# A change to a kernel

A Trainium2 kernel in raw Bass. Each change is traced through the code before it is run; then its result is given, and at the end why.

## The inputs

From the reference program:

~~~python
kernel_name = 'mk_decoder_preln_d1_seqx_r8_92bb44'
~~~

The reference program's inputs, by name, type and shape:

~~~text
x: float32 [8, 256, 256]
ctx_1024: float32 [8, 64, 128]
mask_BxS2_bf1: bool [8, 64]
L0_attn_weight_qkv: float32 [3072, 256]
L0_attn_weight_proj: float32 [256, 2048]
L0_xattn_Wq: float32 [256, 2048]
L0_xattn_Wk: float32 [128, 1024]
L0_xattn_Wv: float32 [128, 1024]
L0_xattn_Wo: float32 [2048, 256]
L0_ffn_gate_kernel: float32 [256, 8]
L0_ffn_w0_kernel: float32 [8, 256, 512]
L0_ffn_w1_kernel: float32 [8, 256, 512]
L0_ffn_wo_kernel: float32 [8, 512, 256]
~~~

## The kernel

This version passes the check below. Parts that the changes do not touch are left out, as marked.

~~~python
import math
from contextlib import ExitStack
import concourse.bass as bass
from concourse import mybir
F32 = mybir.dt.float32
F32R = mybir.dt.float32r
BF16 = mybir.dt.bfloat16
I32 = mybir.dt.int32
U8 = mybir.dt.uint8
ALU = mybir.AluOpType
ACT = mybir.ActivationFunctionType
AX_X = mybir.AxisListType.X
P = 128
# ... lines 14 to 24 left out
def mm3(pe, out, lhsT, rhs, first, last):
    pe.matmul(out, lhsT.hi, rhs.hi, start=first, stop=False, skip_group_check=True)
    pe.matmul(out, lhsT.hi, rhs.lo, start=False, stop=False, skip_group_check=True)
    return pe.matmul(out, lhsT.lo, rhs.hi, start=False, stop=last, skip_group_check=True)
class Common:
    pass
class Banks:
    def __init__(self):
        self.uses, self.at = {}, {}
    def use(self, bank, name):
        order = self.uses.setdefault(bank, [])
        order.append(name)
        self.at[name] = (bank, len(order))
    def bank(self, name):
        return self.at[name][0]
    def count(self, name):
        return self.at[name][1]
def self_attention(nc, cm, w_qkv, w_proj):
    S, HID, NT, D, HC = cm.S, cm.HID, cm.NT, P, cm.HC
    NH = w_proj.shape[1]
    NKV = (w_qkv.shape[2] // D - NH) // 2
    QPG = NH // NKV
    PAIRS, TP, TT = cm.PAIRS, cm.TP, cm.TT
    SCALE = float(D) ** -0.5
    UNITS = 2 * NH
    GROUPS = UNITS // QPG
# ... lines 51 to 54 left out
    x_all, ident, bank = cm.x_all, cm.ident, cm.bank
    hole, wide, high_end = cm.Room(cm, "a", cm.Z_AT, cm.KEEP_AT), cm.Room(cm, "a", cm.W_AT + 16384, cm.WO_AT), \
        cm.Room(cm, "a", cm.WO_AT + 4096, cm.END)
# ... lines 58 to 70 left out
    WqkvT = wide.split("WqkvT", [P, HC, (NH + 2 * NKV) * D])
    WprojT = wide.split("WprojT", [P, NH, HID])
# ... lines 73 to 75 left out
    stage = cm.Room(cm, "a", high_end.at, cm.END).tile("stage", [P, 6, 1024])
    v = high_end.split("v", [P, TT, NKV * D])
    oT = high_end.split("oT", [P, QPG, 2, P])
    xnT = high_end.split("xnT", [P, HC, TP])
# ... lines 80 to 86 left out
    part = {n: WqkvT[:, :, at] for n, at in zip(("k", "q0", "v", "q1", "q2", "q3"), qkv)}
    part.update({"p%d" % i: WprojT[:, at, :] for i, at in enumerate(proj)})
    view = {n: w_qkv[:, :, at] for n, at in zip(("k", "q0", "v", "q1", "q2", "q3"), qkv)}
    view.update({"p%d" % i: w_proj[:, at, :] for i, at in enumerate(proj)})
    slots = [stage[:, i, :] for i in range(6)] + \
            [cm.WqT[:].rearrange("p h k -> p (h k)")[:, i * 1024:(i + 1) * 1024] for i in range(4)]
    staged = {n: slots[i].rearrange("p (a b) -> p a b", a=part[n].hi.shape[1]) for i, n in enumerate(PIECES)}
    split_at = {0: "q1", 3: "p0", 5: "q2", 9: "p1", 13: "q3", 17: "p2", 21: "p3"}
    full = {n: sem("full_" + n) for n in ("q", "t", "s0", "s1", "o0", "o1", "y0")}
# ... lines 96 to 106 left out
    first = [(("xt", 0, 0), "q"), (("xt", 0, 1), "t"), (("k", 0, 0), "o0"), (("q", 0, 0, 0), "o1"),
             (("q", 0, 0, 1), "y0"), (("q", 0, 0, 2), "q")]
# ... lines 109 to 174 left out
    with nc.Block() as block:
        @block.sync
        def _(sp):
            sp.dma_start(x_all[:, 0:TT, :], x_v[:, 0:TT, :]).then_inc(x_loaded, 16)
            for n in PIECES:
                sp.dma_start(staged[n], view[n]).then_inc(w_loaded[n], 16)
            sp.dma_start(x_all[:, TT:, :], x_v[:, TT:, :]).then_inc(x_rest_loaded, 16)
            sp.wait_ge(w_lo, len(PIECES))
            cm.load_cross_inputs(sp)
            sp.wait_ge(nobody_made, 2)
            sp.dma_start(cm.slots.rearrange("(n p) r -> p n r", p=P),
                         nobody[:].unsqueeze(1).to_broadcast([P, cm.slots.shape[0] // P, cm.ROW]))\
                .then_inc(cm.cleared, 16)
            sp.dma_start(cm.out[NT * P:, :], nobody[:, 0:HID]).then_inc(cm.cleared, 16)
            last = ("xt", PAIRS - 1, 1)
            sp.wait_ge(full[banks.bank(last)], banks.count(last))
            cm.load_cross_keys(sp)
        @block.gpsimd
        def _(pool):
# ... lines 194 to 206 left out
            pool.iota(nobody[:, HID:HID + 1].bitcast(I32), pattern=[[0, 1]], base=NT * P, channel_multiplier=1)\
# ... lines 208 to 213 left out
            for s in range(2, ALL + 2):
                u = s - 2
                pool.wait_ge(rinv_ready, u + 1)
                for i, (a, b) in enumerate(((0, P), (P, CW))):
# ... lines 218 to 223 left out
        def _(act):
            def high(name):
# ... lines 226 to 230 left out
                act.wait_ge(full[n], banks.count(name))
# ... lines 232 to 235 left out
            def exponential(u):
                act.wait_ge(masked_ready, 2 * (u + 1))
                if u >= 3:
                    act.wait_ge(full["t"], banks.count(("t", u - 3)))
                for i, (a, b) in enumerate(((0, P), (P, CW))):
# ... lines 241 to 249 left out
            for name, _ in first[3:]:
# ... lines 251 to 267 left out
        def _(dve):
# ... lines 269 to 314 left out
            for name, _ in first[3:]:
                low(name)
            dve.wait_ge(mask_made, 3)
            for s in range(STEPS):
# ... lines 319 to 323 left out
                if s < ALL:
                    n = banks.bank(("s", s))
                    dve.wait_ge(full[n], banks.count(("s", s)))
                    for i, (a, b) in enumerate(((0, P), (P, CW))):
# ... lines 328 to 354 left out
        def _(pe):
# ... lines 356 to 367 left out
            def fill(name):
# ... lines 369 to 375 left out
                elif what == "v":
                    t = name[2]
                    for c in range(HC):
                        ins = mm3(pe, bank[n][:], xnT[:, c, t * P:(t + 1) * P], WqkvT[:, c, V_AT:Q_AT],
                                  c == 0, c == HC - 1)
                else:
                    col = K_AT + name[2] * D if what == "k" else Q_AT + (QPG * name[2] + name[3]) * D
                    for c in range(HC):
                        ins = mm3(pe, bank[n][:], WqkvT[:, c, col:col + D], xnT[:, c, :], c == 0, c == HC - 1)
                ins.then_inc(full[n], 1)
            def scores(u):
# ... lines 387 to 394 left out
                mm3(pe, bank[n][:, P:CW], qT[:, i, b * S + P:b * S + S], kT[:, g, b * S:b * S + S],
                    True, True).then_inc(full[n], 1)
            def transposes(u):
# ... lines 398 to 401 left out
                ins.then_inc(full["t"], 1)
            def values(G):
                p, g, b, _ = unit(G * QPG)
# ... lines 405 to 410 left out
                mm3(pe, bank["o0"][:], vg[:, 2 * b, :], pT[:, 0, :, :].view("p h q -> p (h q)"), True, True)\
                    .then_inc(full["o0"], 1)
                wait_free(("o", G, 1))
                mm3(pe, bank["o1"][:], vg[:, 2 * b, :], pT[:, 1, :, :].view("p h q -> p (h q)"), True, False)
                mm3(pe, bank["o1"][:], vg[:, 2 * b + 1, :], pT[:, 2, :, :].view("p h q -> p (h q)"), False, True)\
                    .then_inc(full["o1"], 1)
            def project(G, i):
                p, g, b, _ = unit(G * QPG)
# ... lines 419 to 425 left out
                for t in range(2):
                    ins = mm3(pe, y[:, t * HID:(t + 1) * HID], oT[:, i, t, :], WprojT[:, h, :],
# ... lines 428 to 439 left out
            for name, _ in first[3:]:
# ... lines 441 to 467 left out
class Order:
    def __init__(self):
        self.at, self.last, self.counts = {}, {}, {}
    def use(self, bank, name, who):
        full, half, free = self.counts.get(bank, (0, 0, 0))
        self.counts[bank] = (full + 1, half + (who == "both"), free + (who != ""))
        self.at[name] = (bank, who, self.counts[bank], self.last.get(bank))
        self.last[bank] = name
    def bank(self, name):
        return self.at[name][0]
    def who(self, name):
        return self.at[name][1]
    def full(self, name):
        return self.at[name][2][0]
# ... lines 482 to 493 left out
def cross_and_experts(nc, cm, mask, Wq, Wk, Wv, Wo, gate, w0, w1, we):
    HID, NT, HC, PAIRS, TP, TT, S = cm.HID, cm.NT, cm.HC, cm.PAIRS, cm.TP, cm.TT, cm.S
    D = P
# ... lines 497 to 503 left out
    NM = NH // 4 * HC
    x_all, ident, bank, slots, out = cm.x_all, cm.ident, cm.bank, cm.slots, cm.out
# ... lines 506 to 508 left out
    ROW = cm.ROW
    ID, WEIGHT = HID, HID + 1
# ... lines 511 to 517 left out
    GROUPS = [(p * TT, TT) for p in range(PAIRS - 1)] + [(NT - TT, TT // 2), (NT - TT // 2, TT // 2)]
    GL = len(GROUPS) - 1
    group_of = {first + i: g for g, (first, n) in enumerate(GROUPS) for i in range(n)}
    def sem(name):
        return cm.sems.enter_context(nc.semaphore("b_" + name))
    def room(at, end):
        return cm.Room(cm, "b", at, end)
    w_room = room(cm.W_AT + 16384, cm.WO_AT)
    wo = w_room.tile("wo", [P, NH, HID])
    VWs = w_room.split("VWs", [P, NG, 2 * HID])
    M = w_room.split("M", [P, HC, 2, NH, S2])
    VW = w_room.split("VW", [P, NG, 2, HID])
    wo_room = room(cm.WO_AT + 4096, cm.PT_HI_AT)
# ... lines 531 to 533 left out
    xnT = wo_room.split("xnT", [P, HC, TP])
    pT_lo = wo_room.tile("pT_lo", [P, 2, NJ, P], F32R)
    pT = Split(room(cm.PT_HI_AT, cm.XN_AT).tile("pT_hi", [P, 2, NJ, P], F32R), pT_lo)
    xn = room(cm.XN_AT, cm.PROB_AT).tile("xn", [P, TT, HID])
    prob = room(cm.PROB_AT, cm.END).tile("prob", [P, 2, NH * S2])
    early = room(cm.PROB_AT, cm.END)
    keep = early.tile("keep", [P, PAIRS * KP])
    share = early.tile("share", [P, P])
    small = room(cm.SMALL_AT, cm.W_AT)
    bias_at = small.at
    bias = small.tile("bias", [P, PAIRS * KP], F32R)
    share_r = small.tile("share_r", [P, P], F32R)
    rowmax = small.tile("rowmax", [P, 2, NH])
    rowsum = small.tile("rowsum", [P, 2, NH])
    rinv = small.tile("rinv", [P, 2, NH])
    ln_stats = small.tile("ln_stats", [P, TT, 6])
    ln_mv = small.tile("ln_mv", [P, TT, 2])
    ln_var = small.tile("ln_var", [P, TT])
    ln_rstd = small.tile("ln_rstd", [P, TT])
    minus_half = small.tile("minus_half", [P, TT])
    g_stats = small.tile("g_stats", [P, TT, 6])
    g_mv = small.tile("g_mv", [P, TT, 2])
    g_var = small.tile("g_var", [P, TT])
    g_rstd = small.tile("g_rstd", [P, TT])
    g_shift = small.tile("g_shift", [P, TT])
    gate_w = small.tile("gate", [P, HC, E])
    experts = small.tile("experts", [P, TT, E])
    onehot = small.tile("onehot", [P, 2, TT, E])
    taken = small.tile("taken", [P, NT, E], BF16)
    sofar = small.tile("sofar", [P, E], BF16)
    sums = small.tile("sums", [P, E])
    earlier = small.tile("earlier", [P, P], BF16)
    ones = small.tile("ones", [P, P], BF16)
    top = small.tile("top", [P, 2, TT])
    chosen = small.tile("chosen", [P, TT])
    gap = small.tile("gap", [P, TT])
    gap_plus = small.tile("gap_plus", [P, TT])
    second = small.tile("second", [P, TT])
    pos = small.tile("pos", [P, 2, TT])
    pos_i = small.tile("pos_i", [P, len(GROUPS), 2, TT], I32)
    small = room(max(cm.KEEP_AT, small.at), cm.W_AT)
    logits = small.tile("logits", [P, TT, E])
    work = small.tile("work", [P, TT, E])
    pair_bytes = TT * HID * 4
    packed_bytes = TT * ROW * 4
    zone_z = room(cm.Z_AT, cm.SMALL_AT).tile("packed_z", [P, TT, ROW])
    zone_x = room(0, packed_bytes).tile("packed_x", [P, TT, ROW])
    zone_y = room(packed_bytes, 2 * packed_bytes).tile("packed_y", [P, TT, ROW])
# ... lines 582 to 590 stand in the diff
    before = late.tile("before", [P, E, E])
    tiles_cmp = late.tile("tiles_cmp", [P, E, NT])
    tile_sums = late.tile("tile_sums", [P, E, E])
    tiles = late.tile("tiles", [P, E])
    start_of = late.tile("start_of", [P, E])
    end_of = late.tile("end_of", [P, E])
    base = late.tile("base", [P, E])
    table = room(cm.X_AT + 2 * pair_bytes, cm.X_AT + 3 * pair_bytes)
    begun = table.tile("begun", [P, TILES, E])
    passed = table.tile("passed", [P, TILES, E])
    place = table.tile("place", [P, TILES, E])
    late = room(bias_at, bias_at + 2048)
    expert_of = late.tile("expert_of", [P, TILES], I32)
    row_of = late.tile("row_of", [P, TILES], I32)
    expert_f = late.tile("expert_f", [P, TILES])
    row_f = late.tile("row_f", [P, TILES])
    W_all = room(cm.W_AT, cm.WO_AT).tile("W", [P, 2 * E, 2, HC * MLP], F32R)
    W = Split(W_all[:, :, 0, :], W_all[:, :, 1, :])
    We = room(cm.WO_AT, cm.PT_HI_AT).tile("We", [P, E, MC, HID])
    rows = room(cm.Z_AT, cm.SMALL_AT).tile("rows", [P, ROWBUFS, ROW])
    loop = room(cm.PT_HI_AT, cm.XN_AT)
    xT = loop.split("xT", [P, 2, HC, P])
    y = loop.tile("y", [P, 2, HID])
    interT = room(cm.PROB_AT + 4096, cm.END).tile("interT", [P, 2, MC, P])
    loop = room(cm.X_AT, cm.IDENT_AT)
    sil = loop.tile("sil", [P, 2, MLP])
    inter = loop.tile("inter", [P, 2, MLP])
    full = {n: sem("full_" + n) for n in bank}
    half = {n: sem("half_" + n) for n in bank if n != "y0"}
    free = {n: sem("free_" + n) for n in bank if n != "y0"}
    wo_loaded, wv_loaded, gate_loaded = sem("wo_loaded"), sem("wv_loaded"), sem("gate_loaded")
    consts = sem("consts")
    mask_ready, share_ready = sem("mask_ready"), sem("share_ready")
    ctx_masked = sem("ctx_masked")
    stats_done, var_ready, rstd_ready, xn_ready = sem("stats_done"), sem("var_ready"), sem("rstd_ready"), sem("xn_ready")
    max_ready, shifted, exp_done = sem("max_ready"), sem("shifted"), sem("exp_done")
    sum_ready, rinv_ready, prob_ready = sem("sum_ready"), sem("rinv_ready"), sem("prob_ready")
    VW_moved = [sem("VW_moved0"), sem("VW_moved1")]
    y_done = full["y0"]
    y_added = sem("y_added")
    g_stats_done, g_var_ready, g_rstd_ready = sem("g_stats_done"), sem("g_var_ready"), sem("g_rstd_ready")
    g_shift_ready, rows_packed, rows_again = sem("g_shift_ready"), sem("rows_packed"), sem("rows_again")
    x_stored, ids_ready = sem("x_stored"), sem("ids_ready")
    routed, taken_ready, gap_ready, gap_exp = sem("routed"), sem("taken_ready"), sem("gap_ready"), sem("gap_exp")
    first_weight, second_weight, pos_ready = sem("first_weight"), sem("second_weight"), sem("pos_ready")
    sofar_ready = sem("sofar_ready")
    scattered = [sem("scattered%d" % g) for g in range(len(GROUPS))]
# ... lines 638 to 646 left out
    start = [("k", 0, 0), ("k", 0, 1), ("v", 0, 0), ("v", 0, 1)] + [("m", 0, i) for i in range(NM)] + \
            [("xt", 0, c) for c in range(HC)] + [("vw", 0, g) for g in range(NG)]
    def fills_at(p, t, part):
        fills = []
        if p + 1 < PAIRS:
            fills = [(name[0], p + 1) + name[1:] for name in {
                (0, 0): [("k", 0)], (0, 1): [("k", 1)], (1, 0): [("v", 0)], (1, 1): [("v", 1)],
                (2, 0): [("vw", g) for g in range(3)], (2, 1): [("vw", g) for g in range(3, NG)],
                (3, 0): [("xt", c) for c in range(HC)] + [("m", i) for i in range(3)],
                (3, 1): [("m", i) for i in range(3, NM)]}[t, part]]
        if 1 <= p < PAIRS and t == 2:
            fills = [("rt", p - 1, c) for c in range(HC)] + fills if part == 0 else fills + [("gate", p - 1, 0)]
        if 2 <= p < PAIRS and (t, part) == (0, 1):
            fills = fills + [("rank", p - 2, 0)]
        if (p, t, part) == (PAIRS - 1, 3, 0):
            fills = fills + [("rank", GL - 2, 0)]
        if (p, t) == (PAIRS, 0):
            fills = [("rt", GL - 1, 0)] if part == 0 else [("gate", GL - 1, 0)]
        if (p, t) == (PAIRS, 1):
            fills = [("rank", GL - 1, 0)] if part == 0 else \
                [("rt", GL, 0), ("gate", GL, 0), ("rank", GL, 0), ("count", GL, 0)]
        return fills
    def packs_at(p, t):
        return p - 1 if 1 <= p < PAIRS and t == 1 else GL - 1 if (p, t) == (PAIRS - 1, 3) else None
    def picks_at(p, t):
        if 1 <= p < PAIRS - 1 and t == 3:
            return p - 1
        return {(PAIRS - 1, 2): GL - 2, (PAIRS, 0): GL - 1}.get((p, t))
    def places_at(p, t):
        if 2 <= p < PAIRS and t == 0:
            return p - 2
        return GL - 2 if (p, t) == (PAIRS - 1, 3) else None
    def second_at(p, t):
        return p - 2 if 2 <= p < PAIRS and t == 1 else None
    def again_by(g):
        return sum(n for (_, n), (_, b) in zip(GROUPS[:g + 1], packed) if b is not None)
# ... lines 683 to 687 left out
    READER = {"k": "act", "v": "act", "rt": "act", "gate": "act", "rank": "dve", "count": "dve"}
    order = Order()
    def use_fill(name, banks, i):
        order.use(banks[i % len(banks)], name, READER.get(name[0], "both"))
    for i, name in enumerate(start):
        use_fill(name, ("q", "t", "s0", "s1", "o0", "o1", "y1"), i)
    for p, t in SLOTS:
        if p < PAIRS:
            for j in range(2):
                order.use((("q", "t"), ("s0", "s1"))[t % 2][j], ("s", p, t, j), "")
        if earlier_tile(p, t, 2):
            order.use("y0", ("y",) + tuple(earlier_tile(p, t, 2)), "")
        for i, name in enumerate(fills_at(p, t, 0) + fills_at(p, t, 1)):
            use_fill(name, ROT[t % 2], i)
        if earlier_tile(p, t, 1):
            for j in range(2):
                order.use(("o0", "o1")[j], ("t",) + tuple(earlier_tile(p, t, 1)) + (j,), "both")
    def dst_of(name):
        what, i = name[0], name[2]
        b = bank[order.bank(name)][:]
# ... lines 708 to 711 left out
        if what == "m":
            h, c = 4 * (i // HC), i % HC
# ... lines 714 to 720 left out
        n = GROUPS[g][1]
        if what == "rt":
            if n < TT:
                return rowsT[g][:].rearrange("p c n -> p (c n)"), b
            return rowsT[g][:, i, :], b
        if what == "gate":
            return logits[:, 0:n, :], b[:, 0:n * E].rearrange("p (t e) -> p t e", e=E)
    def count(q, j, c=0):
        return j + c if q is None else q * UNROLL + (j + c)
    def wait(eng, sem, q, j, c):
        if q is not None or j + c > 0:
            eng.wait_ge(sem, count(q, j, c))
    def wait_added(eng, q, j, c):
        if q is not None:
            eng.wait_ge(row_added, q * 16 * UNROLL + 16 * (j + c))
        elif j + c > 0:
            eng.wait_ge(row_added, 16 * (j + c))
    def all_tiles(eng, run):
        for j in range(PEEL):
            run(None, j)
        with eng.Fori(0, (TILES - PEEL - UNROLL) // UNROLL) as q:
            for j in range(PEEL, PEEL + UNROLL):
                run(q, j)
        for j in range(TILES - UNROLL, TILES):
            run(None, j)
    with nc.Block() as block:
        @block.sync
        def _(sp):
            sp.dma_start(wv[:], Wv).then_inc(wv_loaded, 16)
            sp.dma_start(wo[:], Wo.rearrange("(h p) n -> p h n", p=P)).then_inc(wo_loaded, 16)
            sp.dma_start(gate_w[:], gate.rearrange("(c p) e -> p c e", p=P)).then_inc(gate_loaded, 16)
            def move(p, b):
                for src, dst in ((VWs.hi, VW.hi), (VWs.lo, VW.lo)):
                    for h in range(2):
                        sp.dma_start(dst[h * S2:(h + 1) * S2, :, b, :].bitcast(F32),
                                     src[b * S2:(b + 1) * S2, :, h * HID:(h + 1) * HID].bitcast(F32))\
                            .then_inc(VW_moved[b], 16)
            def store_x(g):
                first, n = GROUPS[g]
                sp.wait_ge(y_added, first + n)
                if g > 0:
                    sp.wait_ge(x_stored, 16 * g)
                sp.dma_start(out[first * P:(first + n) * P, :].rearrange("(t p) k -> p t k", p=P),
                             x_all[:, first:first + n, :]).then_inc(x_stored, 16)
            for p in range(PAIRS):
                for g in range(NG):
                    at = ("vw", p, g)
                    sp.wait_ge(free[order.bank(at)], order.free(at))
                for b in range(2):
                    if p > 0:
                        sp.wait_ge(y_done, TT * (p - 1) + 2 * b + 2)
                    move(p, b)
                if p > 0:
# ... lines 774 to 779 stand in the diff
            def load_rows(q, j):
                wait_added(sp, q, j, 1 - ROWBUFS)
                at = sp.value_load(row_of[0:1, bass.ds(count(q, j), 1)], min_val=0, max_val=EMPTY)
                sp.dma_start(rows[:, j % ROWBUFS, :], slots[bass.ds(at, P), :]).then_inc(rows_loaded[j % ROWBUFS], 16)
            all_tiles(sp, load_rows)
            sp.wait_ge(row_added, 16 * TILES)
        @block.gpsimd
        def _(pool):
            pool.memset(minus_half[:], -0.5).then_inc(consts, 1)
            pool.memset(share[:], 1.0 / P).then_inc(consts, 1)
            pool.wait_ge(consts, 2)
            def power(p):
                pool.wait_ge(var_ready, p + 1)
                pool.tensor_tensor(ln_rstd[:], ln_var[:], minus_half[:], ALU.pow).then_inc(rstd_ready, 1)
            def group_power(g):
                n = GROUPS[g][1]
                if g > 0:
                    pool.wait_ge(rows_packed, sum(m for _, m in GROUPS[:g]))
                pool.wait_ge(g_var_ready, g + 1)
                pool.tensor_tensor(g_rstd[:, 0:n], g_var[:, 0:n], minus_half[:, 0:n], ALU.pow).then_inc(g_rstd_ready, 1)
            def ids(g):
                first, n = GROUPS[g]
                if g == 0:
                    pool.wait_ge(cm.cleared, 32)
                if g == 1:
                    pool.wait_ge(full[order.bank(("gate", 0, 0))], order.full(("gate", 0, 0)))
                if g == 2:
                    pool.wait_ge(scattered[0], 16 * 2 * TT)
                    pool.wait_ge(full[order.bank(("gate", 1, 0))], order.full(("gate", 1, 0)))
# ... lines 809 to 816 stand in the diff
                                  channel_multiplier=1).then_inc(ids_ready, 1)
            ids_by = [sum((a is not None) + (b is not None) for a, b in packed[:g + 1]) for g in range(len(GROUPS))]
            def scatter(g, k):
                first, n = GROUPS[g]
                if k == 0:
                    pool.wait_ge(pos_ready, g + 1)
                    pool.wait_ge(ids_ready, ids_by[g])
                    pool.wait_ge(first_weight, g + 1)
                    pool.wait_ge(rows_packed, first + n)
                else:
                    pool.wait_ge(second_weight, g + 1)
                    if packed[g][1] is not None:
                        pool.wait_ge(rows_again, again_by(g))
                rows_of = packed[g][k] if packed[g][k] is not None else packed[g][0]
                for t in range(n):
                    pool.indirect_dma_start(slots[:, :], bass.IndirectOffsetOnAxis(pos_i[:, g, k, t:t + 1], 0),
                                            rows_of[:, t, :], None).then_inc(scattered[g], 16)
            power(0)
            pool.memset(ones[:], 1.0).then_inc(consts, 1)
            for e in range(E):
                pool.memset(experts[:, :, e:e + 1], float(e)).then_inc(consts, 1)
            pool.wait_ge(consts, E + 3)
            pool.affine_select(earlier[:], ones[:], pattern=[[1, P]], base=-1, channel_multiplier=-1,
                               compare_op=ALU.is_ge, fill=0.0).then_inc(consts, 1)
            ids(0)
            for p, t in SLOTS:
                q = p * TT + t
                if (p, t) == (2, 0):
                    ids(1)
                if (p, t) == (3, 0):
                    ids(2)
                if (p, t) == (3, 1):
                    group_power(2)
                    pool.iota(before[:], pattern=[[1, E], [-1, E]], base=0, channel_multiplier=0,
                              allow_small_or_imprecise_dtypes=True).then_inc(late_consts, 1)
                    pool.iota(numbers[:], pattern=[[1, TILES]], base=0, channel_multiplier=0,
                              allow_small_or_imprecise_dtypes=True).then_inc(late_consts, 1)
                    pool.iota(steps_of[:], pattern=[[0, E], [P, NT]], base=0, channel_multiplier=0,
                              allow_small_or_imprecise_dtypes=True).then_inc(late_consts, 1)
                    pool.wait_ge(late_consts, 3)
                    pool.memset(steps_of[:, :, 0:1], -1.0).then_inc(late_consts, 1)
                elif packs_at(p, t) is not None:
                    if packs_at(p, t) == GL - 1:
                        ids(GL - 1)
                    group_power(packs_at(p, t))
                if p < PAIRS:
                    pool.wait_ge(rinv_ready, q + 1)
                    pr = prob[:, t % 2, :].rearrange("p (h s) -> p h s", s=S2)
                    pool.tensor_tensor(pr, pr, rinv[:, t % 2, :].unsqueeze(2).to_broadcast([P, NH, S2]), ALU.mult)\
                        .then_inc(prob_ready, 1)
                if t == 1 and p + 1 < PAIRS:
                    power(p + 1)
                if places_at(p, t) is not None:
                    scatter(places_at(p, t), 0)
                    if packed[places_at(p, t)][1] is not None:
                        scatter(places_at(p, t), 1)
                if second_at(p, t) is not None:
                    scatter(second_at(p, t), 1)
            ids(GL)
            group_power(GL)
            for g in (GL - 1, GL):
                for k in range(2):
                    scatter(g, k)
            pool.wait_ge(x_stored, 16 * len(GROUPS))
            for j in range(TILES):
                pool.wait_ge(y_copied, j + 1)
                wait_added(pool, None, j, 0)
                pool.indirect_dma_start(out[:, :],
                                        bass.IndirectOffsetOnAxis(rows[:, j % ROWBUFS, ID:ID + 1].bitcast(I32), 0),
                                        y[:, j % 2, :], None, compute_op=ALU.add).then_inc(row_added, 16)
        @block.scalar
        def _(act):
            def high(name):
                n, who = order.bank(name), order.who(name)
                if who == "dve":
                    return
                dst, src = dst_of(name)
# ... lines 894 to 903 stand in the diff
                act.activation(dst.hi if who == "both" else dst, src, ACT.Copy)\
                    .then_inc(half[n] if who == "both" else free[n], 1)
            def pack(g):
                first, n = GROUPS[g]
                if g == 0:
                    act.wait_ge(cm.cleared, 32)
                if g == 2:
                    act.wait_ge(scattered[0], 16 * 2 * TT)
                if g == 3:
                    act.wait_ge(scattered[1], 16 * 2 * TT)
                act.wait_ge(g_shift_ready, g + 1)
                for rows_of, done in zip(packed[g], (rows_packed, rows_again)):
                    if rows_of is not None:
                        for i in range(n):
                            act.activation(rows_of[:, i, 0:HID], x_all[:, first + i, :], ACT.Identity,
                                           scale=g_rstd[:, i:i + 1], bias=g_shift[:, i:i + 1]).then_inc(done, 1)
            def pack_again(g):
                first, n = GROUPS[g]
                for i in range(n):
                    act.wait_ge(rows_packed, first + i + 1)
                    act.activation(packed[g][1][:, i, 0:HID], packed[g][0][:, i, 0:HID], ACT.Copy).then_inc(rows_again, 1)
            def exp_gap(g):
                n = GROUPS[g][1]
                act.wait_ge(gap_ready, g + 1)
                act.activation(gap[:, 0:n], gap[:, 0:n], ACT.Exp).then_inc(gap_exp, 1)
            def load_w(e):
                for half_of, w in enumerate((w0, w1)):
                    act.dma_start(W.lo[:, 2 * e + half_of, :].bitcast(F32).rearrange("p (c n) -> p c n", c=HC),
                                  w[e].rearrange("(c p) n -> p c n", p=P)).then_inc(w_loaded[e], 16)
            def load_we(e):
                act.dma_start(We[:, e, :, :], we[e].rearrange("(c p) n -> p c n", p=P)).then_inc(we_loaded, 16)
            def split_hi(*of):
                for i in of:
                    act.wait_ge(w_loaded[i // 2], 32)
                    act.activation(W.hi[:, i, :], W.lo[:, i, :].bitcast(F32), ACT.Copy).then_inc(w_hi, 1)
            def tile_highs(p, t):
                if earlier_tile(p, t, 1):
                    for j in range(2):
                        high(("t",) + tuple(earlier_tile(p, t, 1)) + (j,))
            act.wait_ge(consts, 2)
            act.activation(share_r[:], share[:], ACT.Copy).then_inc(share_ready, 1)
            for name in start:
                high(name)
            for p, t in SLOTS:
                if p < PAIRS:
                    act.wait_ge(shifted, 2 * (p * TT + t + 1))
# ... lines 950 to 961 left out
                if (p, t) == (PAIRS, 1):
                    exp_gap(GL - 1)
# ... lines 964 to 967 left out
                    pack_again(GL)
# ... lines 969 to 986 left out
            exp_gap(GL)
# ... lines 988 to 1003 left out
            def copy_hi(q, j):
                act.wait_ge(xt_full, count(q, j, 1))
                act.activation(xT.hi[:, j % 2, :, :].rearrange("p c n -> p (c n)"), bank[XT_BANK][:, 0:HC * P],
# ... lines 1007 to 1010 left out
        def _(dve):
            step = Steps()
            def low(name):
                n = order.bank(name)
                if order.who(name) == "both":
# ... lines 1016 to 1019 left out
                    dve.wait_ge(half[n], order.half(name))
# ... lines 1021 to 1026 left out
            def tile(p, t):
                return x_all[:, p * TT + t, :]
# ... lines 1029 to 1042 left out
            def softmax_shift(p, t):
                q, heads = p * TT + t, NH // 2
                for j in range(2):
                    n = order.bank(("s", p, t, j))
                    dve.wait_ge(full[n], order.full(("s", p, t, j)))
# ... lines 1048 to 1050 left out
                if earlier_tile(p, t, 2):
                    for j in range(2):
                        at = ("t",) + tuple(earlier_tile(p, t, 2)) + (j,)
                        dve.wait_ge(full[order.bank(at)], order.full(at))
                for j in range(2):
                    n = order.bank(("s", p, t, j))
# ... lines 1057 to 1069 left out
            def residual(p, t):
                n = order.bank(("y", p, t))
                dve.wait_ge(full[n], order.full(("y", p, t)))
                dve.tensor_tensor(tile(p, t), bank[n][:, 0:HID], tile(p, t), ALU.add).then_inc(y_added, 1)
            def group_stats(p, t):
                q = p * TT + t
                g = group_of[q]
                first, n = GROUPS[g]
# ... lines 1078 to 1085 left out
            def group_shift(g):
                n = GROUPS[g][1]
# ... lines 1088 to 1090 left out
            def pack(g):
                first, n = GROUPS[g]
                dve.wait_ge(g_rstd_ready, g + 1)
                for i in range(n):
                    dve.tensor_scalar(packed[g][0][:, i, 0:HID], x_all[:, first + i, :], g_mv[:, i, 0:1],
                                      g_rstd[:, i:i + 1], ALU.subtract, ALU.mult).then_inc(rows_packed, 1)
            def pick_two(g):
                first, n = GROUPS[g]
# ... lines 1099 to 1101 left out
                at = ("gate", g, 0)
                dve.wait_ge(free[order.bank(at)], order.free(at))
# ... lines 1104 to 1119 left out
                        dve.scalar_tensor_tensor(lg, hot[:, 0, :, :], NEVER, lg, ALU.mult, ALU.add)\
                            .then_inc(routed, step.one())
                        dve.wait_ge(routed, step.n)
                dve.tensor_tensor(taken[:, first:first + n, :], hot[:, 0, :, :], hot[:, 1, :, :], ALU.add)\
                    .then_inc(taken_ready, 1)
                dve.tensor_tensor(gap[:, 0:n], top[:, 1, 0:n], top[:, 0, 0:n], ALU.subtract).then_inc(gap_ready, 1)
            def place_rows(g):
                first, n = GROUPS[g]
                hot, slot = onehot[:, :, 0:n, :], work[:, 0:n, :]
                b = bank[order.bank(("rank", g, 0))]
                placed = free[order.bank(("rank", g, 0))]
                dve.wait_ge(gap_exp, g + 1)
                dve.tensor_scalar(gap_plus[:, 0:n], gap[:, 0:n], 1.0, None, ALU.add).then_inc(routed, step.one())
                dve.wait_ge(full[order.bank(("rank", g, 0))], order.full(("rank", g, 0)))
                dve.scalar_tensor_tensor(slot, experts[:, 0:n, :], float(REGION),
                                         b[:, 0:n * E].rearrange("p (t e) -> p t e", e=E),
                                         ALU.mult, ALU.add).then_inc(placed, 1)
                dve.wait_ge(routed, step.n)
                dve.reciprocal(packed[g][0][:, :, WEIGHT], gap_plus[:, 0:n]).then_inc(first_weight, 1)
                dve.wait_ge(placed, order.free(("rank", g, 0)))
                dve.tensor_tensor(hot, slot.unsqueeze(1).to_broadcast([P, 2, n, E]), hot, ALU.mult)\
                    .then_inc(routed, step.one())
                dve.wait_ge(first_weight, g + 1)
                if packed[g][1] is not None:
                    dve.tensor_tensor(packed[g][1][:, :, WEIGHT], gap[:, 0:n], packed[g][0][:, :, WEIGHT], ALU.mult)\
                        .then_inc(second_weight, 1)
                else:
                    dve.tensor_tensor(second[:, 0:n], gap[:, 0:n], packed[g][0][:, :, WEIGHT], ALU.mult)\
                        .then_inc(routed, step.one())
                dve.wait_ge(routed, step.n)
                dve.tensor_reduce(pos[:, :, 0:n], hot, AX_X, ALU.add).then_inc(routed, step.one())
                dve.wait_ge(routed, step.n)
                dve.tensor_copy(pos_i[:, g, :, 0:n], pos[:, :, 0:n]).then_inc(pos_ready, 1)
                if g < GL:
                    dve.tensor_reduce(sums[:], taken[:, first:first + n, :].rearrange("p t e -> p e t"), AX_X, ALU.add)\
                        .then_inc(routed, step.one())
                    dve.wait_ge(routed, step.n)
                    if g == 0:
                        dve.tensor_copy(sofar[:], sums[:]).then_inc(sofar_ready, 1)
                    else:
                        dve.wait_ge(sofar_ready, g)
                        dve.tensor_tensor(sofar[:], sofar[:], sums[:], ALU.add).then_inc(sofar_ready, 1)
            def weigh_again(g):
                dve.wait_ge(scattered[g], 16 * TT)
                dve.tensor_copy(packed[g][0][:, :, WEIGHT], second[:]).then_inc(second_weight, 1)
            def tile_table():
# ... lines 1166 to 1171 stand in the diff
                                  steps_of[:], ALU.is_gt).then_inc(free[n], 1)
                dve.wait_ge(free[n], order.free(at))
                dve.tensor_reduce(tiles[:], tiles_cmp[:], AX_X, ALU.add).then_inc(routed, step.one())
                dve.wait_ge(routed, step.n)
                dve.tensor_tensor(tile_sums[:], tiles[:].unsqueeze(1).to_broadcast([P, E, E]), before[:], ALU.mult)\
                    .then_inc(routed, step.one())
                dve.wait_ge(routed, step.n)
                dve.tensor_reduce(start_of[:], tile_sums[:], AX_X, ALU.add).then_inc(routed, step.one())
                dve.wait_ge(routed, step.n)
                dve.tensor_tensor(end_of[:], start_of[:], tiles[:], ALU.add).then_inc(routed, step.one())
                dve.scalar_tensor_tensor(base[:], experts[:, 0, :], float(REGION // P), start_of[:], ALU.mult, ALU.subtract)\
                    .then_inc(routed, step.one())
                by_tile = numbers[:].unsqueeze(2).to_broadcast([P, TILES, E])
                dve.tensor_tensor(begun[:], start_of[:].unsqueeze(1).to_broadcast([P, TILES, E]), by_tile, ALU.is_le)\
                    .then_inc(routed, step.one())
                dve.wait_ge(routed, step.n)
                dve.tensor_tensor(passed[:], end_of[:].unsqueeze(1).to_broadcast([P, TILES, E]), by_tile, ALU.is_le)\
                    .then_inc(routed, step.one())
                dve.tensor_tensor(place[:], base[:].unsqueeze(1).to_broadcast([P, TILES, E]), by_tile, ALU.add)\
                    .then_inc(routed, step.one())
                dve.wait_ge(routed, step.n)
                dve.tensor_reduce(expert_f[:], passed[:], AX_X, ALU.add).then_inc(routed, step.one())
                dve.tensor_tensor(begun[:], begun[:], passed[:], ALU.subtract).then_inc(routed, step.one())
                dve.wait_ge(routed, step.n)
                dve.tensor_scalar(expert_of[:], expert_f[:], float(E - 1), None, ALU.min).then_inc(table_ready, 1)
                dve.scalar_tensor_tensor(place[:], place[:], float(-EMPTY // P), begun[:], ALU.add, ALU.mult)\
                    .then_inc(routed, step.one())
                dve.wait_ge(routed, step.n)
                dve.tensor_reduce(row_f[:], place[:], AX_X, ALU.add).then_inc(routed, step.one())
                dve.wait_ge(routed, step.n)
                dve.tensor_scalar(row_of[:], row_f[:], float(P), float(EMPTY), ALU.mult, ALU.add).then_inc(table_ready, 1)
            def tile_lows(p, t):
                if earlier_tile(p, t, 1):
                    for j in range(2):
                        low(("t",) + tuple(earlier_tile(p, t, 1)) + (j,))
            dve.wait_ge(cm.cross_loaded, 16 * 4)
            dve.tensor_copy(keep[:], keep_u8[:]).then_inc(mask_ready, 1)
            dve.wait_ge(mask_ready, 1)
            dve.tensor_tensor(ctxT[:], ctxT[:], keep[:], ALU.mult).then_inc(ctx_masked, 1)
            layer_norm_stats(0)
            mean_and_variance(0)
            dve.tensor_scalar(bias[:], keep[:], -1.0, -NEG, ALU.add, ALU.mult).then_inc(mask_ready, 1)
            normalize(0)
            for name in start:
                low(name)
# ... lines 1217 to 1250 left out
            pack(GL)
            place_rows(GL - 1)
            pick_two(GL)
            place_rows(GL)
# ... lines 1255 to 1257 left out
            def copy_lo(q, j):
                dve.wait_ge(xt_hi, count(q, j, 1))
                dve.tensor_tensor(xT.lo[:, j % 2, :, :].rearrange("p c n -> p (c n)"), bank[XT_BANK][:, 0:HC * P],
                                  xT.hi[:, j % 2, :, :].rearrange("p c n -> p (c n)").bitcast(F32),
                                  ALU.subtract).then_inc(xt_lo, 1)
            def copy_y(q, j):
                dve.wait_ge(y_full, count(q, j, 1))
                wait_added(dve, q, j, -1)
                dve.tensor_scalar(y[:, j % 2, :], bank[Y_BANK][:, 0:HID], rows[:, j % ROWBUFS, WEIGHT:WEIGHT + 1],
# ... lines 1267 to 1283 left out
        def _(pe):
            def wait_free(name):
                prior = order.before(name)
# ... lines 1287 to 1292 left out
                else:
                    pe.wait_ge(free[order.bank(prior)], order.free(prior))
            def copied(name):
                pe.wait_ge(free[order.bank(name)], order.free(name))
            def fill(name):
                what, p, i = name
                n = order.bank(name)
# ... lines 1300 to 1313 left out
                elif what == "m":
# ... lines 1315 to 1317 left out
                    for j in range(4):
                        h, c = 4 * (i // HC) + j, i % HC
# ... lines 1320 to 1329 left out
                elif what == "rt":
                    ins = transpose_rows(p, i, bank[n])
                elif what == "gate":
# ... lines 1333 to 1337 left out
                ins.then_inc(full[n], 1)
            def transpose_rows(g, i, b):
                first, n = GROUPS[g]
                pe.wait_ge(rows_packed, first + n)
                for c in ((i,) if n == TT else range(HC)):
                    for t in range(n):
                        at = (c * n + t) * P if n < TT else t * P
                        ins = pe.transpose(b[:, at:at + P], packed[g][0][:, t, c * P:(c + 1) * P], ident[:])
                return ins
            def gate_logits(g, b):
                n = GROUPS[g][1]
                for c in range(HC if n == TT else 1):
                    copied(("rt", g, c))
                if g == 0:
                    pe.wait_ge(gate_loaded, 16)
                for t in range(n):
                    for c in range(HC):
                        ins = pe.matmul(b[:, t * E:(t + 1) * E], rowsT[g][:, c, t * P:(t + 1) * P], gate_w[:, c, :],
                                        start=c == 0, stop=c == HC - 1, skip_group_check=True)
                return ins
            def ranks(g, b):
                first, n = GROUPS[g]
# ... lines 1360 to 1373 left out
            def counts(b):
                first, n = GROUPS[GL]
# ... lines 1376 to 1380 left out
            def scores(p, t):
# ... lines 1382 to 1384 left out
                if t == 0:
                    for c in range(HC):
# ... lines 1387 to 1390 left out
                for j in range(2):
                    n = order.bank(("s", p, t, j))
                    wait_free(("s", p, t, j))
                    for c in range(HC):
# ... lines 1395 to 1398 left out
                    pe.matmul(bank[n][:].rearrange("p (h s) -> p h s", s=S2), share_r[:], masked,
                              start=False, stop=True, skip_group_check=True).then_inc(full[n], 1)
            def transposes(p, t):
                pe.wait_ge(prob_ready, p * TT + t + 1)
                for j in range(2):
                    n = order.bank(("t", p, t, j))
# ... lines 1405 to 1408 left out
                    ins.then_inc(full[n], 1)
            def outputs(p, t):
                b = t // 2
                n = order.bank(("y", p, t))
# ... lines 1413 to 1417 left out
                for j in range(NJ):
                    ins = mm3(pe, bank[n][:, 0:HID], pT[:, t % 2, j, :], VW[:, j, b, :], j == 0, j == NJ - 1)
                ins.then_inc(full[n], 1)
# ... lines 1421 to 1436 left out
            def xt(q, j):
# ... lines 1438 to 1440 left out
                for c in range(HC):
# ... lines 1442 to 1446 left out
            def hidden(q, j, e, half_of, banks, done):
                for c in range(HC):
                    w = Split(*[a[:, bass.ds(e * 2 + half_of, 1), c * MLP:(c + 1) * MLP]
                                .rearrange("p a n -> p (a n)") for a in (W.hi, W.lo)])
                    ins = mm3(pe, bank[banks[j % 2]][:], xT[:, j % 2, c, :], w, c == 0, c == HC - 1)
# ... lines 1452 to 1458 left out
            def outputs_of(q, j, e):
                pe.wait_ge(it_copied, count(q, j, 1))
                wait(pe, y_copied, q, j, 0)
                for m in range(MC):
                    w = We[:, bass.ds(e, 1), m, :].rearrange("p a n -> p (a n)")
                    ins = pe.matmul(bank[Y_BANK][:, 0:HID], interT[:, j % 2, m, :], w,
# ... lines 1465 to 1487 left out
class Room:
    def __init__(self, cm, prefix, at, end):
        self.cm, self.prefix, self.at, self.end = cm, prefix, at, end
    def tile(self, name, shape, dt=F32):
        size = (2 if dt is BF16 else 1 if dt is U8 else 4) * math.prod(shape[1:])
        made = self.cm.nc.alloc_sbuf_tensor_at(self.prefix + "_" + name, shape, dt, offset=BASE + self.at)
        self.at += -(-size // 32) * 32
        assert self.at <= self.end, (name, self.at, self.end)
        return made
    def split(self, name, shape):
        return Split(self.tile(name + "_hi", shape, F32R), self.tile(name + "_lo", shape, F32R))
def decoder_layer(nc, x, ctx_in, mask, w_qkv, w_proj, Wq, Wk, Wv, Wo, gate, w0, w1, wo, out):
    cm = Common()
    cm.nc, cm.Room = nc, Room
    cm.x, cm.out = x, out
    cm.B, cm.S, cm.HID = x.shape
    cm.HC = cm.HID // P
    cm.NT = cm.B * cm.S // P
    cm.PAIRS = cm.B // 2
    cm.TP = 2 * cm.S
    cm.TT = cm.TP // P
    cm.ROW = cm.HID + 2
    E, tokens = w0.shape[0], cm.NT * P
    packed = cm.TT * cm.ROW * 4
    cm.X_AT = 64
    cm.IDENT_AT = cm.X_AT + cm.NT * cm.HID * 4
    cm.CTX_AT = cm.IDENT_AT + P * 4
    cm.Z_AT = cm.CTX_AT + cm.PAIRS * P * 4
    cm.SMALL_AT = cm.Z_AT + packed
    cm.W_AT = 28512
    cm.KEEP_AT = cm.W_AT - cm.PAIRS * P
    cm.WO_AT = cm.W_AT + 131072
    cm.PT_HI_AT = cm.WO_AT + 32768
    cm.XN_AT = cm.PT_HI_AT + 8192
    cm.PROB_AT = cm.XN_AT + 4096
    cm.END = cm.PROB_AT + 8192
    with ExitStack() as ctx:
        cm.sems = ctx
        cm.bank = {n: ctx.enter_context(nc.psum_tensor("bank_" + n, [P, 512], F32))
                   for n in ("q", "t", "s0", "s1", "o0", "o1", "y0", "y1")}
        cm.x_all = Room(cm, "x", cm.X_AT, cm.IDENT_AT).tile("all", [P, cm.NT, cm.HID])
        cm.ident = Room(cm, "x", cm.IDENT_AT, cm.CTX_AT).tile("ident", [P, P])
        cm.slots = nc.dram_tensor("slots", [E * tokens + P, cm.ROW], F32).ap()
        cross_width = cm.PAIRS * 2 * mask.shape[1]
        cm.WqT = Room(cm, "x", cm.W_AT, cm.WO_AT).tile("WqT", [P, Wq.shape[1], cm.HID])
        cm.wk = Room(cm, "x", cm.WO_AT, cm.END).tile("wk", [P, Wk.shape[1]])
        cm.ctxT = Room(cm, "x", cm.CTX_AT, cm.Z_AT).tile("ctxT", [P, cross_width])
        cm.keep_u8 = Room(cm, "x", cm.KEEP_AT, cm.W_AT).tile("keep_u8", [P, cross_width], U8)
        cm.cross_loaded = ctx.enter_context(nc.semaphore("cross_loaded"))
        cm.cleared = ctx.enter_context(nc.semaphore("cleared"))
# ... lines 1538 to 1543 left out
        cm.load_cross_inputs, cm.load_cross_keys = load_cross_inputs, load_cross_keys
        self_attention(nc, cm, w_qkv, w_proj)
        cross_and_experts(nc, cm, mask, Wq, Wk, Wv, Wo, gate, w0, w1, wo)
# ... lines 1547 to 1565 left out
def kernel(**inputs):
# ... lines 1567 to 1573 left out
    for name in _INS:
# ... lines 1575 to 1578 left out
        args.append(nc.dram_tensor(f"in_{name}_dram", a.shape, _mybir.dt.from_np(a.dtype), kind="ExternalInput").ap())
    for i, (shape, dtype) in enumerate(_OUTS):
        dt = _mybir.dt.from_np(_np.dtype(dtype))
        args.append(nc.dram_tensor(f"out_{i}_dram", shape, dt, kind="ExternalOutput").ap())
# ... lines 1583 to 1585 left out
~~~

## The check

Each version is built for the chip and then run in the instruction-level simulator with its race detector on. The run must end, and the outputs must be finite and agree with the reference within bounds. A version can fail by a data race, a semaphore race, a deadlock, NaN or inf, wrong values, a read of memory that it has not written, or a refusal by the build. The simulator fills memory that was never written with NaN and refuses most reads of bytes that still belong to an earlier tile.

## Change 1, to the kernel above

~~~diff
--- before.py
+++ after.py
@@ -582,9 +582,9 @@
     zone_n = room(cm.XN_AT, cm.END).tile("packed_n", [P, TT, ROW])
     packed = [(zone_z, None), (zone_x, None), (zone_z, zone_y),
               (zone_x[:, 0:2, :], zone_x[:, 2:4, :]), (zone_n[:, 0:2, :], zone_n[:, 2:4, :])]
-    rowsT = [room(cm.X_AT + first * HID * 4, cm.IDENT_AT).tile("rowsT%d" % g, [P, HC, n * P])
-             for g, (first, n) in enumerate(GROUPS[:GL])]
-    rowsT.append(room(cm.PROB_AT + 64, cm.END).tile("rowsT%d" % GL, [P, HC, GROUPS[GL][1] * P]))
+    rowsT_at = [cm.X_AT, cm.X_AT + pair_bytes, cm.XN_AT, cm.XN_AT, cm.PROB_AT + 64]
+    rowsT = [room(at, cm.END).tile("rowsT%d" % g, [P, HC, n * P])
+             for g, (at, (_, n)) in enumerate(zip(rowsT_at, GROUPS))]
     late = room(cm.CTX_AT, cm.Z_AT)
     steps_of = late.tile("steps_of", [P, E, NT])
     numbers = late.tile("numbers", [P, TILES])
@@ -774,6 +774,7 @@
                     store_x(p - 1)
             for g in (GL - 1, GL):
                 store_x(g)
+            sp.wait_ge(x_stored, 16 * len(GROUPS))
             sp.wait_ge(table_ready, 2)
             for g, (_, n) in enumerate(GROUPS):
                 sp.wait_ge(scattered[g], 16 * 2 * n)
@@ -809,8 +810,8 @@
                 if g == GL - 1:
                     pool.wait_ge(scattered[1], 16 * 2 * TT)
                 if g == GL:
-                    last = ("t", PAIRS - 1, TT - 2, 1)
-                    pool.wait_ge(full[order.bank(last)], order.full(last))
+                    for last in (("t", PAIRS - 1, TT - 2, 1), ("gate", GL - 1, 0)):
+                        pool.wait_ge(full[order.bank(last)], order.full(last))
                 for rows_of in packed[g]:
                     if rows_of is not None:
                         pool.iota(rows_of[:, :, ID].bitcast(I32), pattern=[[P, n]], base=first * P,
@@ -894,10 +895,8 @@
                 if name[0] == "vw" and name[1] > 0 and name[2] == 0:
                     for moved in VW_moved:
                         act.wait_ge(moved, 64 * name[1])
-                if name[0] == "rt" and name[1] < GL and name[2] == 0:
+                if name[0] == "rt" and name[1] < 2 and name[2] == 0:
                     act.wait_ge(x_stored, 16 * (name[1] + 1))
-                    if packed[name[1]][1] is not None:
-                        act.wait_ge(rows_again, again_by(name[1]))
                 if name[0] == "gate" and name[1] > 0:
                     act.wait_ge(taken_ready, name[1])
                 act.wait_ge(full[n], order.full(name))
@@ -1166,6 +1165,7 @@
                 at = ("count", GL, 0)
                 n = order.bank(at)
                 dve.wait_ge(late_consts, 4)
+                dve.wait_ge(x_stored, 16 * (GL - 1))
                 dve.tensor_scalar(before[:], before[:], 0.0, None, ALU.is_gt).then_inc(routed, step.one())
                 dve.wait_ge(full[n], order.full(at))
                 dve.tensor_tensor(tiles_cmp[:], bank[n][:, 0:E].unsqueeze(2).to_broadcast([P, E, NT]),
~~~

### Trace

1. Hunks in order.
   - `rowsT`: groups 0 and 1 keep their places over x, groups 2 and 3 move to `cm.XN_AT`, group 4 stays at `PROB_AT + 64`.
   - sync: a wait for `x_stored` at 16 * len(GROUPS) before the table wait.
   - `ids(GL)`: a second wait, on the full semaphore of `("gate", GL - 1, 0)`.
   - act `high`: the `x_stored` wait now covers only `rt` groups 0 and 1, and the `rows_again` wait is gone.
   - `tile_table`: a dve wait for `x_stored` at 16 * (GL - 1).

2. Sizes. `xn` is [P, TT, HID] in the 4096 bytes from XN_AT to PROB_AT, so TT = 4 gives HID = 256, HC = 2. With NT = 16 and PAIRS = 4: X_AT = 64, IDENT_AT = 16448, CTX_AT = 16960, Z_AT = 19008, SMALL_AT = 23136, KEEP_AT = 28000, which fits W_AT = 28512. GROUPS = (0,4), (4,4), (8,4), (12,2), (14,2), so GL = 4. `rowsT` takes 2 * 512 * 4 = 4096 bytes for n = 4 and 2048 for n = 2. Group 2 ends exactly at PROB_AT and group 3 at XN_AT + 2048. Names stay distinct, and `zip` gives five entries. Groups 0 and 1 lie at 64 and 4160, as before. No build limit is touched.

3. Does `rowsT[2]` overwrite a live `xn`? `("rt", 2, c)` is filled at slot (3,2), part 0. The last `xn` contents are for pair 3, transposed by fills `("xt", 3, c)` at slot (2,3). The act copy first executes `act.wait_ge(full[n], order.full(name))` for rt 2, which the PE increments after those transposes. The Trainium skill states that matmuls start and complete in program order, so the `xn` reads are finished. The transposes themselves consumed a finished `xn`, so its writes are earlier too. There is no pair 4 to normalize. Closed.

4. Does `rowsT[3]` overwrite `rowsT[2]` before gate 2 reads it? Gate 2 is the last fill of slot (3,2), part 1; rt 3 is filled at (4,0), part 0. Act copies rt 3 after its full, which follows gate 2 on the PE. `rt` has READER "act", so no dve `low` touches it. For n = 2 the destination is the whole [P, 2*256], 512 columns from the bank. Closed.

5. `zone_n` spans XN_AT to XN_AT + 4128 and now overlaps both moved tiles, plus 32 bytes of prob slot 0. Its first writer is the iota in `ids(4)`, which waits for full of `("t", 3, 2, 1)` and of gate 3. Gate 3 is the last reader of `rowsT[3]`, and gate 2 is earlier on the PE. The body writer is `pack(GL)` on dve: `dve.wait_ge(g_rstd_ready, g + 1)` with value 5. That fifth increment comes from `group_power(4)`, issued by Pool after `ids(4)` has passed its waits. So pack(4) follows gate 3. `pack_again(GL)` waits for `rows_packed`, and weights come after pack. Closed.

6. Can the new Pool wait form a cycle? Gate 3 is in slot (4,0), part 1. It needs `copied(("rt", 3, 0))`, which act supplies once `rows_packed` reaches 14 and the PE transposes. Group 3's packing needs the fourth `g_rstd_ready`, which Pool gives at slot (3,3), before `ids(4)`. The PE's prob needs for (3,3) are also given by Pool in the loop. `scatter(2, 0)` and `scatter(2, 1)` come before, as they did. Rank 3 and everything of group 4 lie in slot (4,1), behind gate 3. Dve's `pack(GL)` blocks dve until gate 3, while gate 3 needs no dve work printed after `pack(GL)`. The left-out loop lines hold the exact placement of earlier dve work. No cycle shows.

7. What did the removed act waits protect? The old `rowsT[2]` and `rowsT[3]` overwrote x tiles 8 to 11 and 12 to 13, so stores and the second packing had to finish. Those tiles are no longer written by these copies. The remaining writer is `table`, at X_AT + 8192 to X_AT + 12288, exactly x tiles 8 to 11. Dve writes `begun` there after waiting for `x_stored` at 48. `store_x(g)` waits for 16 * g before issuing, so store 3 cannot contribute until 48 is reached; 48 means stores 0, 1 and 2 have landed. The Trainium skill warns about two in-flight DMAs sharing a semaphore, and this chain prevents that.

8. On act, the readers of x tiles 8 to 11 are the packing activations for group 2. `begun` is written after `place_rows(GL)`, or at least after full of the count fill in slot (4,1). That chain contains act copies for gates 3 and 4, behind group 2's packing on act. ScalarE is stated to be strict FIFO, so the rows_again reads are past. Closed on the printed chain.

9. Does loss of `rows_again` in act let `g_rstd` be overwritten early? `group_power(3)` waits for `rows_packed` 12 and `g_var_ready` 4. The latter needs residual (3,1), which needs PE outputs from act's copies of `("t", 3, 1, j)` at slot (3,2). Packing 2 belongs to slot (3,1), where `packs_at` gives 2, earlier on act. For group 4, `g_var_ready` 5 needs residual (3,3) in slot (4,1), behind act copies in (4,0). The exact act placement is left out, yet the wait removed sat on act, ahead of its rt copy. Nothing printed loses an order here.

10. `zone_y` and `zone_x` reuse. x groups 0 and 1 remain covered by x_stored 16 and 32 before rt 0 and 1. `ids(1)` and `ids(2)` still wait for gates 0 and 1. Packs 2 and 3 still wait for scattered[0] and scattered[1]. Later `sil` and `inter` cover only X_AT onwards, not tiles 12 to 15 if their 8192 bytes follow MLP = 512; a store still running there is excluded anyway by the new SP wait for 80.

11. Do the added `x_stored` waits hang? SP issues all five stores before waiting for 80; they need `y_added` 16, reached at residual (3,3). Dve has added tile 11 long before `tile_table`, and store 2 is issued at p = 3 behind moves that depend on copies and `y_done`, not on the table. Both complete.

12. Weighing. The riskiest new access is the group 4 packing over `rowsT[3]` at XN_AT. It is closed by the gate wait in `ids(GL)` followed by `g_rstd_ready`. The table over x tiles 8 to 11 is closed by `dve.wait_ge(x_stored, 16 * (GL - 1))`. The residual doubt lies in the left-out act and dve loop lines. The forecast is that the version passes.

Verdict before the run: it passes the check (chance of passing: 86 in 100).

### Result

The version passed the check. It also gave the right result on a Trainium2 chip.

## Why change 1 passed

A near version failed with a data race:

~~~text
RaceCondition: Single-core race (core 0)
WRITE(b_begun_6663) without proper synchronization with prior op READ(x_all_49) that updates b_x_stored to 48, but this WRITE only waited on b_x_stored >= 32. The prior op is SDMA packets on HWDGE queue of SP (qSPDynamicHW) engines 0,1,2,3,4,5,6,7,8,9,10,11,12,13,14,15 (#55 on engine 0).
Prior Instruction I-6762 :  SP DMACopy wait:S[b_x_stored]>=32 out=[dt.float32@out_0_dram_set+262144:[[256, 128], [32768, 4], [1, 256]]] in=[dt.float32@x_all_49_set+2048:[[4096, 128], [256, 4], [1, 256]]] queue=qSPDynamicHW mode=Copy oob_is_err=True cce_op=AluOpType.bypass single_packet=False ant_dge_precooked=True  update:S[b_x_stored]+=16
[cut]
~~~

From that version to this one:

~~~diff
--- before.py
+++ after.py
@@ -1166,4 +1166,5 @@
                 n = order.bank(at)
                 dve.wait_ge(late_consts, 4)
+                dve.wait_ge(x_stored, 16 * (GL - 1))
                 dve.tensor_scalar(before[:], before[:], 0.0, None, ALU.is_gt).then_inc(routed, step.one())
                 dve.wait_ge(full[n], order.full(at))
~~~

The easiest place to break is the dispatch table. `table` starts at `cm.X_AT + 2 * pair_bytes`, the bytes of x tiles 8 to 11, and `store_x(2)` reads exactly those tiles. In the original kernel, the act condition `name[1] < GL` made the copy of `rt` group 2 wait for `x_stored` at 48. That order then reached dve through the later gate and count fills. Moving `rowsT[2]` and `rowsT[3]` to `cm.XN_AT` allows the act wait to shrink to `name[1] < 2`, which leaves only 32 inherited.

The near version lacks just `dve.wait_ge(x_stored, 16 * (GL - 1))`. Its message names the write of `b_begun` against the DMA read of `x_all` that brings `b_x_stored` to 48, ordered only by 32. The input offset 2048 with 4 blocks of 256 is tiles 8 to 11. With GL = 4 the added line waits for 48. `store_x` issues store 3 only after 48, so 48 means stores 0, 1 and 2 have completed.

The deciding rule comes from the message and the code: a compute write over a DMA's source must be ordered after that DMA's completion, here by a wait for its full count. A new overlap, `zone_n` over `rowsT[3]`, is ordered by the new wait on `("gate", GL - 1, 0)` in `ids(GL)`, followed by `group_power(GL)` and `dve.wait_ge(g_rstd_ready, g + 1)`. No run without that gate wait is shown here.

The trace in hindsight. The forecast was right. Step 7 decided it: it put the table at x tiles 8 to 11, computed the dve wait as 48 and showed from `store_x` that a later store cannot supply that count. The near version's message confirms the same pair and the same number. Step 5 closed the `zone_n` overlap through gate 3 and the fifth `g_rstd_ready`. 

The message also confirms the inferred shapes of step 2: row 4096, 256 per tile, 4 tiles in `store_x(2)`. Steps 6, 8 and 9 rested partly on the left-out act and dve loops, and step 10 on an assumed MLP of 512. The simulator and chip passes give no sign of a fault there, though the left-out order itself stays unread.

To carry over. When a buffer moves and a wait on its old bytes is narrowed, look for later writers of those old bytes that inherited the order through that wait, and check that each still waits for the DMA's full count.
